# A change to a kernel

A Trainium2 kernel in raw Bass. Each change is traced through the code before it is run; then its result is given, and at the end why.

## The inputs

The reference program's inputs, by name, type and shape:

~~~text
x: float32 [64, 64, 256]
cond_256: float32 [64, 64]
cond_64: float32 [64, 64]
mask_SxS_bk1: bool [64, 64]
L0_cond_input_basis: float32 [64, 256]
L0_cond_mode_to_rank: float32 [64, 64]
L0_cond_output_basis: float32 [64, 256]
L0_ffn_router_w: float32 [256, 8]
L0_ffn_router_b: float32 [8]
L0_ffn_W1: float32 [8, 256, 128]
L0_ffn_b1: float32 [8, 128]
L0_ffn_W2: float32 [8, 128, 256]
L0_ffn_b2: float32 [8, 256]
L1_cond_Wq: float32 [256, 256]
L1_cond_Wk: float32 [256, 256]
L1_cond_Wv: float32 [256, 256]
L1_cond_Wo: float32 [256, 256]
L1_cond_rms_scale: float32 [256]
L1_cond_Wc: float32 [512, 64]
L1_cond_bc: float32 [512]
L1_ffn_clip_x: float32 [1]
L1_ffn_clip_down: float32 [1]
L1_ffn_w_gate: float32 [704, 256]
L1_ffn_w_up: float32 [704, 256]
L1_ffn_w_down: float32 [256, 704]
~~~

## The kernel

This version passes the check below. Parts that the changes do not touch are left out, as marked.

~~~python
from contextlib import ExitStack
import concourse.bass as bass
from concourse import mybir
F32 = mybir.dt.float32
F32R = mybir.dt.float32r
BF16 = mybir.dt.bfloat16
U8 = mybir.dt.uint8
ALU = mybir.AluOpType
ACT = mybir.ActivationFunctionType
AX_X = mybir.AxisListType.X
RMAX = bass.bass_isa.ReduceOp.max
RADD = bass.bass_isa.ReduceOp.add
P = 128
D = 256
KT = D // P
BATCH = 64
SEQ = 64
TOK = BATCH * SEQ
CH = 512
CHUNKS = TOK // CH
CB = CH // SEQ
TILES = CH // P
R = 64
NE = 8
HEADS = 16
DH = D // HEADS
HH = HEADS // KT
HP = HH // 2
PAIRS = BATCH // 2
FF = 704
MT = -(-FF // P)
# ... lines 32 to 38 left out
class Order:
    def __init__(self, engine, sem, base=0):
        self.engine, self.sem, self.base, self.n = engine, sem, base, 0
    def add(self, instruction):
        self.n += 1
        instruction.then_inc(self.sem, 1)
        return self.n
# ... lines 46 to 50 left out
def need(engine, sem, value):
    if not isinstance(value, int) or value > 0:
        engine.wait_ge(sem, value)
# ... lines 54 to 57 left out
class Memory:
    def __init__(self, nc, scope, prefix):
        self.nc, self.scope, self.prefix = nc, scope, prefix
    def sb(self, name, shape, dt=F32):
        return self.scope.enter_context(self.nc.sbuf_tensor(self.prefix + name, shape, dt))
    def banks(self, n):
        return [self.scope.enter_context(self.nc.psum_tensor(f"{self.prefix}bank{i}", [P, CH], F32)) for i in range(n)]
    def sem(self, name):
        return self.scope.enter_context(self.nc.semaphore(self.prefix + name))
def prepare(nc, w, io):
    with ExitStack() as scope:
# ... lines 69 to 79 left out
        b2_pad = s.sb("b2_pad", [P, D])
        cond = s.sb("cond", [R, BATCH])
        wc_t = s.sb("wc_t", [R, 4, P])
        bc = s.sb("bc", [P, 4])
        rms_w = s.sb("rms_w", [P, KT])
        mask8 = s.sb("mask8", [P, SEQ], U8)
# ... lines 86 to 101 stand in the diff
        dve = s.sem("dve")
        gram_ready, row_ready, row_used = s.sem("gram_ready"), s.sem("row_ready"), s.sem("row_used")
        proj_ready, proj_scaled, proj_high, proj_low = (s.sem(n) for n in ("proj_ready", "proj_scaled", "proj_high", "proj_low"))
        fold_ready, fold_high, fold_used = s.sem("fold_ready"), s.sem("fold_high"), s.sem("fold_used")
        silu_ready, mod_ready = s.sem("silu_ready"), s.sem("mod_ready")
        inv_ready, shifted, ints_ready, turned, turned_used = (
            s.sem(n) for n in ("inv_ready", "shifted", "ints_ready", "turned", "turned_used"))
        chol_done, root_ready, m_turned, m_copied, q_ready, q_signed, q_turned = (
            s.sem(n) for n in ("chol_done", "root_ready", "m_turned", "m_copied", "q_ready", "q_signed", "q_turned"))
        ident = w["ident"]
        with nc.Block() as block:
            @block.sync
            def _(sp):
                sp.dma_start(raw[:, :], io["raw"]).then_inc(ld_chol, 16)
                sp.dma_start(ident[:, :], io["ident"]).then_inc(ld_chol, 16)
                sp.dma_start(w["below"][:, :], io["below"]).then_inc(ld_chol, 16)
                sp.dma_start(raw_t[:, :], io["raw_t"]).then_inc(ld_raw_t, 16)
                for i in range(2):
                    half = slice(i * R, (i + 1) * R)
                    sp.dma_start(ib_t[:, :, i, :], io["ib_t"]).then_inc(ld_proj, 16)
# ... lines 122 to 133 stand in the diff
                nc.gpsimd.memset(w["rb"][:, :], 0.0).then_inc(pads_set, 1)
                nc.gpsimd.memset(rw[:, :, :], 0.0).then_inc(pads_set, 1)
                nc.gpsimd.memset(rows_gu[:, MT - 1, :], 1.0).then_inc(pads_set, 1)
                nc.gpsimd.memset(rows_gu[:, 2 * MT - 1, :], 1.0).then_inc(pads_set, 1)
                nc.gpsimd.memset(int_d[:, :, FF:MT * P], 0.0).then_inc(pads_set, 1)
                nc.gpsimd.memset(w["magic"][:, :], MAGIC).then_inc(pads_set, 1)
                nc.gpsimd.memset(w["mask_pad"][:, :, :, :], 0.0).then_inc(pads_set, 1)
# ... lines 141 to 146 stand in the diff
                for i in range(2):
                    half = slice(i * R, (i + 1) * R)
                    act.dma_start(w["rank"][half, :], io["rank_t"]).then_inc(ld_const, 16)
# ... lines 150 to 156 stand in the diff
                act.dma_start(w["prio"][:, :], io["prio"]).then_inc(ld_const, 16)
                act.dma_start(cond[:, :], io["cond_t"]).then_inc(ld_mod, 16)
                act.dma_start(wc_t[:, :, :], io["wc_t"]).then_inc(ld_mod, 16)
                act.dma_start(bc[:, :], io["bc"]).then_inc(ld_mod, 16)
                act.dma_start(rms_w[:, :], io["rms_w"]).then_inc(ld_mod, 16)
                act.dma_start(w["clips"][:, :], io["clips"].partition_broadcast(P)).then_inc(ld_mod, 16)
                act.dma_start(rows_gu[:, 0:MT - 1, :], io["gate"]).then_inc(ld_ffn, 16)
                act.dma_start(rows_gu[0:TAIL, MT - 1, :], io["gate_tail"]).then_inc(ld_ffn, 16)
# ... lines 165 to 172 left out
                def fold(i):
                    act.wait_ge(fold_ready, i + 1)
                    n = P if i == 0 else CH
                    high = w["rw_high"][:, :] if i == 0 else w["w1_high"][:, (i - 1) * CH:i * CH]
                    nc.scalar.activation(high, bank[2 + i][:, 0:n], ACT.Copy).then_inc(fold_high, 1)
                for i in range(3):
                    project(i)
                    fold(i)
                act.wait_ge(ld_mod, 16 * 5)
# ... lines 182 to 187 stand in the diff
                        project(4)
                    nc.scalar.activation(rows_gu[:, i, :], rows_gu[:, i, :], ACT.Identity,
                                         scale=inv[:, i:i + 1], bias=w["magic"][:, 0:1]).then_inc(shifted, 1)
                for i in range(KT):
                    k = 2 * MT + i
                    nc.scalar.activation(rows_d[:, i, :], rows_d[:, i, :], ACT.Identity,
                                         scale=inv[:, k:k + 1], bias=w["magic"][:, 0:1]).then_inc(shifted, 1)
                def turned_copy(i):
                    act.wait_ge(turned, i + 1)
                    n = 1024 if i < 4 else 512
                    dst = w["gu_t"][:, i * 1024:i * 1024 + n] if i < 3 else w["down_t"][:, (i - 3) * 1024:(i - 3) * 1024 + n]
# ... lines 199 to 210 left out
            def _(pe):
# ... lines 212 to 236 left out
                def turn(i):
# ... lines 238 to 241 left out
                    for b in range(8 if i < 4 else 4):
                        n = 8 * i + b
                        if i < 3:
                            src = int_gu[:, n % (2 * MT), (n // (2 * MT)) * P:(n // (2 * MT) + 1) * P]
                        else:
                            n -= 24
                            src = int_d[:, n % KT, (n // KT) * P:(n // KT + 1) * P]
# ... lines 249 to 272 left out
            def _(v):
# ... lines 274 to 282 left out
                def low(c):
                    v.wait_ge(proj_high, c + 1)
                    part = w["hid"][R:P, c * CH:(c + 1) * CH]
                    nc.vector.tensor_tensor(part, proj[R:P, :], part.bitcast(F32), ALU.subtract).then_inc(proj_low, 1)
                def fold_low(i):
                    v.wait_ge(fold_high, i + 1)
                    n = P if i == 0 else CH
                    high = w["rw_high"][:, :] if i == 0 else w["w1_high"][:, (i - 1) * CH:i * CH]
# ... lines 291 to 301 left out
                def masks():
                    me.link(nc.vector.tensor_copy(maskf[:, :], mask8[:, :]))
                    me.add(nc.vector.tensor_scalar(w["mask_neg"][:, :], maskf[:, :], MASKED, None, ALU.mult))
                    me.link(nc.vector.tensor_reduce(count[:, 0:1], maskf[:, :], AX_X, ALU.add))
                    me.link(nc.vector.tensor_scalar(count[:, 0:1], count[:, 0:1], -1.0, float(SEQ), ALU.mult, ALU.add))
                    me.link(nc.vector.reciprocal(count[:, 1:2], count[:, 0:1]))
                    me.link(nc.vector.tensor_scalar(w["no_key"][:, :], count[:, 1:2], 0.0, None, ALU.mult))
                def side(j):
# ... lines 310 to 328 left out
                    if j in (38, 39):
                        i = j - 38
                        v.wait_ge(shifted, MT * (i + 1))
                        part = rows_gu[:, MT * i:MT * (i + 1), :]
# ... lines 333 to 344 left out
                nc.vector.scalar_tensor_tensor(elim[:, 0:R], ident[0:R, 0:R], EPS_GRAM, bank[0][0:R, 0:R],
                                               ALU.mult, ALU.add).then_inc(row_used, 1)
                me.wait()
                for j in range(R):
                    v.wait_ge(row_ready, j + 1)
                    if j == 2:
                        v.wait_ge(ld_const, 16 * 7)
# ... lines 352 to 358 stand in the diff
                        me.wait()
                        for g in (1, 3):
                            q = slice(32 * g, 32 * g + 32)
                            me.add(nc.vector.tensor_tensor(w["b2_high"][q, :], b2_pad[q, :],
                                                           w["b2_high"][q, :].bitcast(F32), ALU.subtract))
                    me.link(nc.vector.reciprocal(col[:, 0:1], bank[0][0:R, 0:1]))
                    me.link(nc.vector.scalar_tensor_tensor(col[:, 1:2], elim[:, j:j + 1], col[:, 0:1],
                                                           w["below"][:, j:j + 1], ALU.mult, ALU.mult))
# ... lines 367 to 389 left out
                high = w["mix_high"][:, :].rearrange("p (a r) -> p a r", a=2)
# ... lines 391 to 393 left out
def route(nc, w):
    with ExitStack() as scope:
# ... lines 396 to 407 left out
        with nc.Block() as block:
            @block.tensor
            def _(pe):
# ... lines 411 to 442 left out
            def _(act):
                def high(c):
# ... lines 445 to 461 left out
            def _(v):
                def scale(c, first):
# ... lines 464 to 470 left out
                    part = w["hid"][R:P, bass.ds(c * CH, CH)]
# ... lines 472 to 503 left out
                me.link(nc.vector.tensor_tensor(a[:, :, :], pick1[:, :, :], pick2[:, :, :], ALU.add))
                me.link(nc.vector.tensor_copy(w["gate_high"][:, :, :], a[:, :, :]))
                me.link(nc.vector.tensor_tensor(w["gate_low"][:, :, :], a[:, :, :], w["gate_high"][:, :, :].bitcast(F32), ALU.subtract))
def experts(nc, w):
    with ExitStack() as scope:
        s = Memory(nc, scope, "moe_")
        bank = s.banks(8)
# ... lines 511 to 668 stand in the diff
        bank = s.banks(8)
        score_bank, prob_bank, val_bank, proj_bank = bank[0:2], bank[2:4], bank[4:6], bank[6]
        q_s = s.sb("q_s", [P, KT, P])
        k_bd = s.sb("k_bd", [P, KT, 2, HH, SEQ])
        v_bd = s.sb("v_bd", [P, KT, 2, HP, 2, DH])
# ... lines 674 to 687 left out
        big = w["big"]
        q_all = big[:, 0:KT * TOK].rearrange("p (t k n) -> p t k n", t=PAIRS, k=KT)
        out_all = big[:, 0:KT * TOK].rearrange("p (t n) -> p t n", t=PAIRS)
        k_all = big[:, KT * TOK:2 * KT * TOK].rearrange("p (t k b n) -> p t k b n", t=PAIRS, k=KT, b=2)
        v_all = big[:, 2 * KT * TOK:3 * KT * TOK].rearrange("p (t b h d) -> p t b h d", t=PAIRS, b=2, d=DH)
# ... lines 693 to 710 left out
        with nc.Block() as block:
            @block.tensor
            def _(pe):
# ... lines 714 to 773 left out
            def _(v):
# ... lines 775 to 918 left out
        big = w["big"]
        out_all = big[:, 0:KT * TOK].rearrange("p (t n) -> p t n", t=PAIRS)
        xn = big[:, 2 * KT * TOK:3 * KT * TOK].rearrange("p (c k n) -> p c k n", c=CHUNKS, k=KT)
        def chunks(engine, body):
            body(0, 0)
            body(1, 1)
            with engine.Fori(1, CHUNKS // 2) as i:
                body(2 * i, 0)
                body(2 * i + 1, 1)
# ... lines 928 to 933 left out
                def body(c, k):
                    need(act, turned, (c - 1) * KT)
                    for t in range(TILES):
                        at = c * TILES + t
                        last = nc.scalar.activation(scaled[:, k, t, :], out_all[:, bass.ds(at, 1), :].rearrange("p a n -> p (a n)"),
                                                    ACT.Copy, scale=inv[:, bass.ds(at, 1)])
                    last.then_inc(scaled_ready, 1)
                chunks(act, body)
            @block.tensor
            def _(pe):
                def body(c, k):
                    pe.wait_ge(scaled_ready, c + 1)
                    for f in range(KT):
                        need(pe, gained_ready, (c - 2) * KT + f + 1)
                        for t in range(TILES):
                            last = nc.tensor.transpose(bank[2 * k + f][:, t * P:(t + 1) * P], scaled[:, k, t, f * P:(f + 1) * P],
                                                       w["ident"][:, :])
                        last.then_inc(turned, 1)
                chunks(pe, body)
# ... lines 953 to 963 left out
                def body(c, k):
                    for f in range(KT):
                        v.wait_ge(turned, c * KT + f + 1)
                        need(v, shifted, (c - 1) * KT + f + 1)
                        nc.vector.tensor_tensor(gained[:, f, :].rearrange("p (b t) -> p b t", t=SEQ),
                                                bank[2 * k + f][:, :].rearrange("p (b t) -> p b t", t=SEQ),
                                                bcast_last(w["gain"][:, f, bass.ds(c * CB, CB)], SEQ),
                                                ALU.mult).then_inc(gained_ready, 1)
                    v.wait_ge(shifted, (c + 1) * KT)
                    nc.vector.tensor_reduce(part_max[:, bass.ds(c, 1)], xn[:, bass.ds(c, 1), :, :].rearrange("p a k n -> p (a k n)"),
                                            AX_X, ALU.max, apply_absolute_value=True).then_inc(max_ready, 1)
# ... lines 975 to 982 left out
                def body(c, k):
                    for f in range(KT):
                        pool.wait_ge(gained_ready, c * KT + f + 1)
                        nc.gpsimd.tensor_tensor(xn[:, bass.ds(c, 1), f, :].rearrange("p a (b t) -> p (a b) t", t=SEQ),
                                                gained[:, f, :].rearrange("p (b t) -> p b t", t=SEQ),
                                                bcast_last(w["shift"][:, f, bass.ds(c * CB, CB)], SEQ),
                                                ALU.add).then_inc(shifted, 1)
# ... lines 990 to 997 left out
    at = slice(0, 2 * MT) if which == 0 else slice(2 * MT, 2 * MT + KT)
    me.link(nc.vector.tensor_scalar(w["out_scale"][:, at], w["row_scale"][:, at], scale, None, ALU.mult))
def ffn_in(nc, w):
    with ExitStack() as scope:
        s = Memory(nc, scope, "ffi_")
        bank = s.banks(6)
        gate_bank, up_bank = bank[0:3], bank[3:6]
# ... lines 1005 to 1013 left out
        big = w["big"]
# ... lines 1015 to 1020 left out
        def chunks(engine, body):
            body(0, 0)
            body(1, 1)
            with engine.Fori(1, CHUNKS // 2 - 1) as i:
                body(2 * i, 0)
                body(2 * i + 1, 1)
            body(CHUNKS - 2, 0)
            body(CHUNKS - 1, 1)
        with nc.Block() as block:
# ... lines 1030 to 1035 left out
                def body(c, k):
                    for i in range(MT):
                        act.wait_ge(gate_ready, c * MT + i + 1)
                        need(act, h_ready, c * MT + i - 2)
                        nc.scalar.activation(silu[0:rows(i), i % 3, :], gate_bank[i % 3][0:rows(i), :], ACT.Silu,
                                             scale=w["out_scale"][0:rows(i), i:i + 1]).then_inc(silu_ready, 1)
                        if i == 1 and live(c + 1):
                            quantise(c + 1)
# ... lines 1044 to 1046 left out
            def _(pe):
                def body(c, k):
                    pe.wait_ge(xq_ready, c + 1)
                    for i in range(MT):
                        for side, out, ready, used in ((0, gate_bank, gate_ready, silu_ready), (1, up_bank, up_ready, h_ready)):
                            need(pe, used, c * MT + i - 2)
                            for f in range(KT):
                                at = (f * 2 * MT + side * MT + i) * P
                                last = nc.tensor.matmul(out[i % 3][0:rows(i), :], w["gu_t"][:, at:at + rows(i)],
                                                        xq[:, k, f, :], start=f == 0, stop=f == KT - 1)
                            last.then_inc(ready, 1)
                chunks(pe, body)
            @block.vector
            def _(v):
# ... lines 1061 to 1090 left out
            def _(pool):
                pool.wait_ge(top_ready, 1)
                nc.gpsimd.partition_all_reduce(top[:, 1:2], top[:, 0:1], P, RMAX).then_inc(all_ready, 1)
def ffn_out(nc, w, out):
    with ExitStack() as scope:
# ... lines 1096 to 1105 left out
        def chunks(engine, body):
            body(0, 0, 0)
            body(1, 1, 0)
            with engine.Fori(1, CHUNKS // 2) as i:
                body(2 * i, 0, i)
                body(2 * i + 1, 1, i)
        with nc.Block() as block:
            @block.scalar
            def _(act):
                with act.Fori(0, CHUNKS) as c:
                    h = h_of(c)
                    nc.scalar.activation(h, h, ACT.Identity, scale=w["quant"][:, 3:4],
                                         bias=w["magic"][:, 0:1]).then_inc(magic_added, 1)
            @block.vector
            def _(v):
# ... lines 1121 to 1127 left out
                def finish(c, k, i):
                    need(v, stored[k], 16 * i)
                    for f in range(KT):
                        v.wait_ge(down_ready, c * KT + f + 1)
                        at = 2 * MT + f
# ... lines 1133 to 1148 left out
            def _(pe):
                def body(c, k, i):
                    pe.wait_ge(hq_ready, c + 1)
                    for f in range(KT):
                        need(pe, y_ready, (c - 2) * KT + f + 1)
                        for j in range(MT):
                            at = (j * KT + f) * P
                            last = nc.tensor.matmul(bank[2 * k + f][:, :], w["down_t"][:, at:at + P], hq[:, k, j, :],
                                                    start=j == 0, stop=j == MT - 1)
                        last.then_inc(down_ready, 1)
                chunks(pe, body)
            @block.sync
            def _(sp):
                def body(c, k, i):
                    sp.wait_ge(y_ready, (c + 1) * KT)
                    sp.dma_start(out[bass.ds(c, 1)].rearrange("a p k n -> p (a k) n"), y[:, k, :, :]).then_inc(stored[k], 16)
                chunks(sp, body)
                sp.wait_ge(stored[0], 16 * CHUNKS // 2)
                sp.wait_ge(stored[1], 16 * CHUNKS // 2)
# ... lines 1168 to 1176 stand in the diff
            "clips": m.sb("clips", [P, 2]),
            "quant": m.sb("quant", [P, 4]),
# ... lines 1179 to 1183 left out
            "mask_neg": m.sb("mask_neg", [P, SEQ], BF16),
# ... lines 1185 to 1188 left out
            "wo": m.sb("wo", [P, KT, D]),
        }
# ... lines 1191 to 1208 stand in the diff
                "spec": f.sb("spec", [P, BATCH]),
# ... lines 1210 to 1218 stand in the diff
            experts(nc, w)
        attention(nc, w)
# ... lines 1221 to 1223 left out
def kernel(**inputs):
    import numpy as np
    import concourse.bacc as bacc
    from concourse.bass_utils import run_bass_kernel_spmd
    a = {name: np.asarray(value) for name, value in inputs.items()}
    def tiles(x):
        return x.reshape(-1, P, x.shape[-1]).transpose(1, 0, 2)
# ... lines 1231 to 1239 stand in the diff
        "rank_t": a["cond_64"].T,
        "raw": a["L0_cond_mode_to_rank"],
# ... lines 1242 to 1245 left out
        "rb": a["L0_ffn_router_b"].reshape(NE, 1),
# ... lines 1247 to 1250 left out
        "wq": tiles(a["L1_cond_Wq"].T),
        "wk": tiles(a["L1_cond_Wk"].T),
        "wv": tiles(a["L1_cond_Wv"].T),
# ... lines 1254 to 1258 left out
        "clips": np.concatenate([a["L1_ffn_clip_x"], a["L1_ffn_clip_down"]]),
        "gate": tiles(gate[:main]),
        "gate_tail": gate[main:],
        "up": tiles(up[:main]),
        "up_tail": up[main:],
        "down": tiles(a["L1_ffn_w_down"]),
        "ident": np.eye(P, dtype=np.float32),
# ... lines 1266 to 1272 stand in the diff
    io = {name[3:]: nc.dram_tensor(name, v.shape, mybir.dt.from_np(v.dtype), kind="ExternalInput").ap()
          for name, v in arrays.items()}
    out = nc.dram_tensor("out", (CHUNKS, P, KT, CH), F32, kind="ExternalOutput").ap()
    build(nc, io, out)
    r = run_bass_kernel_spmd(nc, [arrays], core_ids=[0])
    y = r.results[0]["out"]
    return y.transpose(0, 3, 2, 1).reshape(BATCH, SEQ, D)
~~~

## The check

Each version is built for the chip and then run in the instruction-level simulator with its race detector on. The run must end, and the outputs must be finite and agree with the reference within bounds. A version can fail by a data race, a semaphore race, a deadlock, NaN or inf, wrong values, a read of memory that it has not written, or a refusal by the build. The simulator fills memory that was never written with NaN and refuses most reads of bytes that still belong to an earlier tile.

## Change 1, to the kernel above

~~~diff
--- before.py
+++ after.py
@@ -86,16 +86,19 @@
         maskf = s.sb("maskf", [P, SEQ])
         count = s.sb("count", [P, 2])
         w1 = w["big"][:, 9216:9216 + KT * NE * P].rearrange("p (k n) -> p k n", k=KT)
-        select = w["big"][:, 11264:11264 + NE * P]
+        select = s.sb("select", [P, NE])
         rw = w["big"][:, 12288:12288 + KT * P].rearrange("p (k n) -> p k n", k=KT)
         rows_gu = w["big"][:, 0:2 * MT * D].rearrange("p (m h) -> p m h", h=D)
         rows_d = w["big"][:, 4096:4096 + KT * FF].rearrange("p (m h) -> p m h", h=FF)
         int_gu = w["big"][:, 6144:6144 + MT * D].bitcast(BF16).rearrange("p (m h) -> p m h", h=D)
         int_d = w["big"][:, 8192:8192 + MT * P].bitcast(BF16).rearrange("p (m i) -> p m i", m=KT)
+        w2_raw = w["big"][:, 16384:16384 + NE * D].rearrange("p (n d) -> p n d", n=NE)
+        qkv_raw = w["big"][:, 18432:18432 + 3 * KT * D].rearrange("p (i k n) -> p i k n", i=3, k=KT)
         absmax = s.sb("absmax", [P, 2 * MT + KT])
         inv = s.sb("inv", [P, 2 * MT + KT])
         ld_chol, ld_const, ld_proj, ld_fold = s.sem("ld_chol"), s.sem("ld_const"), s.sem("ld_proj"), s.sem("ld_fold")
-        ld_raw_t, ld_b2 = s.sem("ld_raw_t"), s.sem("ld_b2")
+        ld_raw_t, ld_b2, ld_split = s.sem("ld_raw_t"), s.sem("ld_b2"), s.sem("ld_split")
+        split_high, split_low = s.sem("split_high"), s.sem("split_low")
         ld_mod, ld_ffn, ld_late = s.sem("ld_mod"), s.sem("ld_ffn"), s.sem("ld_late")
         ld_x = [s.sem(f"ld_x{c}") for c in range(CHUNKS)]
         pads_set, b2_set = s.sem("pads_set"), s.sem("b2_set")
@@ -122,12 +125,11 @@
                     sp.dma_start(w["spec"][half, :], io["cond_t"]).then_inc(ld_proj, 16)
                 for c in range(CHUNKS):
                     sp.dma_start(w["x"][:, :, c * CH:(c + 1) * CH], io["x"][c]).then_inc(ld_x[c], 16)
-                sp.dma_start(w["wq"][:, :, :], io["wq"]).then_inc(ld_late, 16)
-                sp.dma_start(w["wk"][:, :, :], io["wk"]).then_inc(ld_late, 16)
-                sp.dma_start(w["wv"][:, :, :], io["wv"]).then_inc(ld_late, 16)
+                sp.dma_start(w2_raw, io["w2"]).then_inc(ld_split, 16)
+                for i, name in enumerate(("wq", "wk", "wv")):
+                    sp.dma_start(qkv_raw[:, i, :, :], io[name]).then_inc(ld_split, 16)
                 sp.dma_start(w["wo"][:, :, :], io["wo"]).then_inc(ld_late, 16)
-                sp.dma_start(w["w2"][:, :, :], io["w2"]).then_inc(ld_late, 16)
-                sp.wait_ge(ld_late, 16 * 5)
+                sp.wait_ge(ld_late, 16)
             @block.gpsimd
             def _(pool):
                 nc.gpsimd.memset(b2_pad[:, :], 0.0).then_inc(b2_set, 1)
@@ -141,6 +143,13 @@
                 pool.wait_ge(b2_set, 1)
                 for g in range(4):
                     pool.dma_start(b2_pad[32 * g:32 * g + NE, :], io["b2"]).then_inc(ld_b2, 16)
+                pool.wait_ge(split_high, 1)
+                nc.gpsimd.tensor_tensor(w["w2_low"][:, :, :], w2_raw, w["w2_high"][:, :, :].bitcast(F32),
+                                        ALU.subtract).then_inc(split_low, 1)
+                for i, name in enumerate(("wq", "wk", "wv")):
+                    pool.wait_ge(split_high, 2 + i)
+                    nc.gpsimd.tensor_tensor(w[name][:, 1, :, :], qkv_raw[:, i, :, :], w[name][:, 0, :, :].bitcast(F32),
+                                            ALU.subtract).then_inc(split_low, 1)
             @block.scalar
             def _(act):
                 act.wait_ge(pads_set, 7)
@@ -150,7 +159,7 @@
                     act.dma_start(ob_t[:, :, i, :], io["ob_t"]).then_inc(ld_fold, 16)
                 act.dma_start(rw[:, :, 0:NE], io["rw"]).then_inc(ld_fold, 16)
                 act.dma_start(w1[:, :, :], io["w1"]).then_inc(ld_fold, 16)
-                act.dma_start(select, io["select"]).then_inc(ld_const, 16)
+                act.dma_start(select[:, :], io["select"]).then_inc(ld_const, 16)
                 act.dma_start(w["rb"][0:NE, :], io["rb"]).then_inc(ld_const, 16)
                 act.dma_start(w["b1"][:, :], io["b1"]).then_inc(ld_const, 16)
                 act.dma_start(w["heads"][:, :], io["heads"]).then_inc(ld_const, 16)
@@ -182,6 +191,10 @@
                 nc.scalar.activation(cond[:, :], cond[:, :], ACT.Silu).then_inc(silu_ready, 1)
                 nc.scalar.activation(w["clips"][:, :], w["clips"][:, :], ACT.Sigmoid).then_inc(silu_ready, 1)
                 project(3)
+                act.wait_ge(ld_split, 16 * 4)
+                nc.scalar.activation(w["w2_high"][:, :, :], w2_raw, ACT.Copy).then_inc(split_high, 1)
+                for i, name in enumerate(("wq", "wk", "wv")):
+                    nc.scalar.activation(w[name][:, 0, :, :], qkv_raw[:, i, :, :], ACT.Copy).then_inc(split_high, 1)
                 act.wait_ge(inv_ready, 1)
                 for i in range(2 * MT):
                     if i == MT:
@@ -352,7 +365,7 @@
                         v.wait_ge(ld_b2, 16 * 4)
                         v.wait_ge(ld_raw_t, 16)
                         v.wait_ge(ld_proj, 16 * 4)
-                        me.add(nc.vector.tensor_copy(w["select"][:, :, :].rearrange("p n m -> p (n m)"), select))
+                        me.add(nc.vector.tensor_copy(w["select"][:, :], select[:, :]))
                     if j == 3:
                         me.add(nc.vector.tensor_copy(w["b2_high"][:, :], b2_pad[:, :]))
                     if j == 4:
@@ -511,158 +524,216 @@
         out_bank, h1_bank, gate_bank, qkv_bank = bank[0:2], bank[2:4], bank[4:6], bank[6:8]
         gate_t = s.sb("gate_t", [P, CH], F32R)
         act_h = s.sb("act_h", [P, 2, CH])
-        gated = s.sb("gated", [P, 2, CH])
-        x2 = s.sb("x2", [P, KT, CH])
-        names = ("mask_ready", "mask_turned", "gate_copied", "h1_ready", "h1_used", "act_ready", "gate_ready",
-                 "gated_ready", "gated_used", "out_ready", "x2_ready", "x2_kept", "qkv_ready", "qk_copied", "v_copied")
-        (mask_ready, mask_turned, gate_copied, h1_ready, h1_used, act_ready, gate_ready,
-         gated_ready, gated_used, out_ready, x2_ready, x2_kept, qkv_ready, qk_copied, v_copied) = (s.sem(n) for n in names)
+        high, low = s.sb("high", [P, 2, CH], F32R), s.sb("low", [P, 2, CH], F32R)
+        x2_high, x2_low = s.sb("x2_high", [P, KT, CH], F32R), s.sb("x2_low", [P, KT, CH], F32R)
+        names = ("mask_ready", "mask_turned", "gate_copied", "h1_ready", "act_ready", "gate_ready", "gated_ready",
+                 "high_ready", "low_ready", "gated_used", "out_ready", "x2_ready", "x2_high_ready", "x2_low_ready",
+                 "qkv_ready", "qk_copied", "v_copied")
+        (mask_ready, mask_turned, gate_copied, h1_ready, act_ready, gate_ready, gated_ready,
+         high_ready, low_ready, gated_used, out_ready, x2_ready, x2_high_ready, x2_low_ready,
+         qkv_ready, qk_copied, v_copied) = (s.sem(n) for n in names)
         big = w["big"]
         q_all = big[:, 0:KT * TOK].rearrange("p (t k n) -> p t k n", t=PAIRS, k=KT)
         k_all = big[:, KT * TOK:2 * KT * TOK].rearrange("p (t k n) -> p t k n", t=PAIRS, k=KT)
         v_all = big[:, 2 * KT * TOK:3 * KT * TOK].rearrange("p (t b h d) -> p t b h d", t=PAIRS, b=2, d=DH)
-        def main_loop(engine, body):
+        AHEAD = 3
+        VG = 2
+        def chunks(engine, body):
             body(0, True, True)
-            body(1, False, True)
-            with engine.Fori(2, CHUNKS) as c:
+            with engine.Fori(1, CHUNKS - 1) as c:
                 body(c, False, True)
-            body(CHUNKS, False, False)
+            body(CHUNKS - 1, False, False)
+        def ahead(c, n, more, do):
+            if n + AHEAD < NE:
+                do(c, n + AHEAD)
+            elif more:
+                do(c + 1, n + AHEAD - NE)
         with nc.Block() as block:
             @block.tensor
             def _(pe):
-                def h1(c, n):
+                def mask_turn(c):
+                    pe.wait_ge(mask_ready, c + 1)
+                    need(pe, qk_copied, (c - 2) * 4 + 3)
+                    for t in range(TILES):
+                        last = nc.tensor.transpose(qkv_bank[0][:, t * P:(t + 1) * P],
+                                                   w["mask_pad"][:, t, :, :].rearrange("p g n -> p (g n)"), w["ident"][:, :])
+                    last.then_inc(mask_turned, 1)
+                def first_layer(c, n):
                     need(pe, act_ready, c * NE + n - 1)
                     rhs = w["hid"][:, bass.ds(c * CH, CH)]
                     nc.tensor.matmul(h1_bank[n % 2][:, :], w["w1_high"][:, n * P:(n + 1) * P], rhs, start=True, stop=False)
                     nc.tensor.matmul(h1_bank[n % 2][:, :], w["w1_low"][:, n * P:(n + 1) * P], rhs,
                                      start=False, stop=True).then_inc(h1_ready, 1)
-                def gate(c, n):
                     if n == 0:
                         pe.wait_ge(gate_copied, c + 1)
                     need(pe, gated_ready, c * NE + n - 1)
-                    nc.tensor.matmul(gate_bank[n % 2][:, :], w["select"][:, n, :], gate_t[:, :],
+                    nc.tensor.matmul(gate_bank[n % 2][:, :], w["select"][:, n:n + 1].to_broadcast([P, P]), gate_t[:, :],
                                      start=True, stop=True).then_inc(gate_ready, 1)
-                def w2(c, n):
-                    if n == 0:
-                        need(pe, x2_ready, c * KT)
-                    pe.wait_ge(gated_ready, c * NE + n + 1)
+                def bias(c):
                     for f in range(KT):
-                        last = nc.tensor.matmul(out_bank[f][:, :], w["w2"][:, n, f * P:(f + 1) * P], gated[:, n % 2, :],
-                                                start=n == 0, stop=False, skip_group_check=True)
-                    last.then_inc(gated_used, 1)
-                def qkv(c, more):
-                    pe.wait_ge(x2_ready, c * KT + KT)
-                    for i in range(6):
-                        if more and i == 0:
-                            pe.wait_ge(gate_copied, c + 2)
-                        elif i == 0:
-                            need(pe, v_copied, c * 2 - 1)
-                        if i == 1:
-                            need(pe, v_copied, c * 2)
-                        if 2 <= i:
-                            pe.wait_ge(qk_copied, c * 4 + i - 1)
+                        need(pe, x2_ready, (c - 1) * KT + f + 1)
+                        nc.tensor.matmul(out_bank[f][:, :], w["b2_high"][:, f * P:(f + 1) * P], gate_t[:, :],
+                                         start=True, stop=False, skip_group_check=True)
+                def second_layer(c, n):
+                    pe.wait_ge(low_ready, c * NE + n + 1)
+                    for f in range(KT):
+                        cols = slice(f * P, (f + 1) * P)
+                        for weight, rows in ((w["w2_high"], high), (w["w2_high"], low), (w["w2_low"], high)):
+                            last = nc.tensor.matmul(out_bank[f][:, :], weight[:, n, cols], rows[:, n % 2, :], start=False,
+                                                    stop=n == NE - 1 and weight is w["w2_low"], skip_group_check=True)
+                        if n == NE - 1:
+                            last.then_inc(out_ready, 1)
+                    nc.tensor.sem_inc(gated_used, 1) if n == NE - 1 else last.then_inc(gated_used, 1)
+                def qkv(c, i):
+                    if i == 0:
+                        pe.wait_ge(x2_low_ready, c * KT + KT)
+                        need(pe, gate_copied, c + 2)
+                    if i == 1:
+                        need(pe, qk_copied, c * 4)
+                    if 2 <= i < 4:
+                        pe.wait_ge(v_copied, c * 2 + i - 1)
+                    if i >= 4:
+                        pe.wait_ge(qk_copied, c * 4 + i - 3)
+                    passes = ((0, x2_high), (0, x2_low), (1, x2_high))
+                    if i < VG:
+                        for t in range(2):
+                            at = (2 * i + t) * P
+                            for k in range(KT):
+                                for part, x2 in passes:
+                                    last = nc.tensor.matmul(qkv_bank[i % 2][:, t * D:(t + 1) * D], x2[:, k, at:at + P],
+                                                            w["wv"][:, part, k, :], start=k == 0 and x2 is x2_high and part == 0,
+                                                            stop=k == KT - 1 and part == 1)
+                    else:
+                        weight = (w["wq"], w["wk"])[(i - VG) // 2]
                         for k in range(KT):
-                            if i < 4:
-                                weight = (w["wq"], w["wk"])[i // 2]
-                                last = nc.tensor.matmul(qkv_bank[i % 2][:, :], weight[:, k, (i % 2) * P:(i % 2 + 1) * P],
-                                                        x2[:, k, :], start=k == 0, stop=k == KT - 1)
-                        if i >= 4:
-                            for t in range(2):
-                                for k in range(KT):
-                                    at = (2 * (i - 4) + t) * P
-                                    last = nc.tensor.matmul(qkv_bank[i % 2][:, t * D:(t + 1) * D], x2[:, k, at:at + P],
-                                                            w["wv"][:, k, :], start=k == 0, stop=k == KT - 1)
-                        last.then_inc(qkv_ready, 1)
+                            for part, x2 in passes:
+                                last = nc.tensor.matmul(qkv_bank[i % 2][:, :], weight[:, part, k, (i % 2) * P:(i % 2 + 1) * P],
+                                                        x2[:, k, :], start=k == 0 and x2 is x2_high and part == 0,
+                                                        stop=k == KT - 1 and part == 1)
+                    last.then_inc(qkv_ready, 1)
                 def body(c, first, more):
-                    if more:
-                        pe.wait_ge(mask_ready, c + 1)
-                        need(pe, v_copied, (c - 1) * 2)
-                        for t in range(TILES):
-                            last = nc.tensor.transpose(qkv_bank[0][:, t * P:(t + 1) * P],
-                                                       w["mask_pad"][:, t, :, :].rearrange("p g n -> p (g n)"), w["ident"][:, :])
-                        last.then_inc(mask_turned, 1)
-                        h1(c, 0)
-                        h1(c, 1)
-                    if not first:
-                        qkv(c - 1, more)
-                    if more:
-                        gate(c, 0)
-                        gate(c, 1)
-                        for n in range(NE):
-                            w2(c, n)
-                            if n + 2 < NE:
-                                h1(c, n + 2)
-                                gate(c, n + 2)
-                        for f in range(KT):
-                            last = nc.tensor.matmul(out_bank[f][:, :], w["b2_high"][:, f * P:(f + 1) * P], gate_t[:, :],
-                                                    start=False, stop=True, skip_group_check=True)
-                        last.then_inc(out_ready, 1)
-                main_loop(pe, body)
+                    bias(c)
+                    for n in range(NE):
+                        second_layer(c, n)
+                        if n == 5 and more:
+                            mask_turn(c + 1)
+                        if n < 6 and not first:
+                            qkv(c - 1, n)
+                        ahead(c, n, more, first_layer)
+                mask_turn(0)
+                for n in range(AHEAD):
+                    first_layer(0, n)
+                chunks(pe, body)
+                for i in range(6):
+                    qkv(CHUNKS - 1, i)
             @block.scalar
             def _(act):
-                def body(c, first, more):
-                    if more:
-                        act.wait_ge(mask_turned, c + 1)
-                        need(act, out_ready, c)
-                        nc.scalar.activation(gate_t[:, :], qkv_bank[0][:, :], ACT.Copy).then_inc(gate_copied, 1)
-                        gelu(c, 0)
-                        gelu(c, 1)
-                    if not first:
-                        for i in range(4):
-                            act.wait_ge(qkv_ready, (c - 1) * 6 + i + 1)
-                            dst = (q_all, k_all)[i // 2][:, bass.ds((c - 1) * TILES, TILES), i % 2, :]
-                            nc.scalar.activation(dst, qkv_bank[i % 2][:, :].rearrange("p (t n) -> p t n", n=P),
-                                                 ACT.Copy).then_inc(qk_copied, 1)
-                    if more:
-                        for n in range(2, NE):
-                            gelu(c, n)
+                def gates(c):
+                    act.wait_ge(mask_turned, c + 1)
+                    need(act, gate_ready, c * NE)
+                    nc.scalar.activation(gate_t[:, :], qkv_bank[0][:, :], ACT.Copy).then_inc(gate_copied, 1)
+                def high_part(c, n):
+                    act.wait_ge(gated_ready, c * NE + n + 1)
+                    need(act, gated_used, c * NE + n - 1)
+                    nc.scalar.activation(high[:, n % 2, :], act_h[:, n % 2, :], ACT.Copy).then_inc(high_ready, 1)
                 def gelu(c, n):
                     act.wait_ge(h1_ready, c * NE + n + 1)
-                    need(act, gated_ready, c * NE + n - 1)
+                    need(act, low_ready, c * NE + n - 1)
                     nc.scalar.activation(act_h[:, n % 2, :], h1_bank[n % 2][:, :], ACT.Gelu,
                                          bias=w["b1"][:, n:n + 1]).then_inc(act_ready, 1)
-                main_loop(act, body)
+                    if n > 0:
+                        high_part(c, n - 1)
+                    elif not isinstance(c, int) or c > 0:
+                        high_part(c - 1, NE - 1)
+                def x2_part(c):
+                    for f in range(KT):
+                        act.wait_ge(x2_ready, c * KT + f + 1)
+                        need(act, qkv_ready, c * 6)
+                        nc.scalar.activation(x2_high[:, f, :], w["x"][:, f, bass.ds(c * CH, CH)],
+                                             ACT.Copy).then_inc(x2_high_ready, 1)
+                def copy(c, i):
+                    act.wait_ge(qkv_ready, c * 6 + i + 1)
+                    dst = (q_all, k_all)[(i - VG) // 2][:, bass.ds(c * TILES, TILES), i % 2, :]
+                    nc.scalar.activation(dst, qkv_bank[i % 2][:, :].rearrange("p (t n) -> p t n", n=P),
+                                         ACT.Copy).then_inc(qk_copied, 1)
+                def body(c, first, more):
+                    for n in range(NE):
+                        if n == 5 and more:
+                            gates(c + 1)
+                        if VG <= n < 6 and not first:
+                            copy(c - 1, n)
+                        ahead(c, n, more, gelu)
+                        if n + AHEAD == NE and not more:
+                            high_part(c, NE - 1)
+                    x2_part(c)
+                gates(0)
+                for n in range(AHEAD):
+                    gelu(0, n)
+                chunks(act, body)
+                for i in range(VG, 6):
+                    copy(CHUNKS - 1, i)
             @block.vector
             def _(v):
+                def low_part(c, n):
+                    v.wait_ge(high_ready, c * NE + n + 1)
+                    need(v, gated_used, c * NE + n - 1)
+                    nc.vector.tensor_tensor(low[:, n % 2, :], act_h[:, n % 2, :], high[:, n % 2, :].bitcast(F32),
+                                            ALU.subtract).then_inc(low_ready, 1)
+                def weigh(c, n):
+                    v.wait_ge(act_ready, c * NE + n + 1)
+                    v.wait_ge(gate_ready, c * NE + n + 1)
+                    nc.vector.tensor_tensor(act_h[:, n % 2, :], act_h[:, n % 2, :], gate_bank[n % 2][:, :],
+                                            ALU.mult).then_inc(gated_ready, 1)
+                    if n > 0:
+                        low_part(c, n - 1)
+                    elif not isinstance(c, int) or c > 0:
+                        low_part(c - 1, NE - 1)
+                def add(c):
+                    for f in range(KT):
+                        v.wait_ge(out_ready, c * KT + f + 1)
+                        x = w["x"][:, f, bass.ds(c * CH, CH)]
+                        nc.vector.tensor_tensor(x, out_bank[f][:, :], x, ALU.add).then_inc(x2_ready, 1)
+                def x2_part(c):
+                    for f in range(KT):
+                        v.wait_ge(x2_high_ready, c * KT + f + 1)
+                        v.wait_ge(x2_ready, c * KT + f + 1)
+                        nc.vector.tensor_tensor(x2_low[:, f, :], w["x"][:, f, bass.ds(c * CH, CH)],
+                                                x2_high[:, f, :].bitcast(F32), ALU.subtract).then_inc(x2_low_ready, 1)
+                def copy(c, i):
+                    v.wait_ge(qkv_ready, c * 6 + i + 1)
+                    src = qkv_bank[i % 2][:, :].rearrange("p (t h j d) -> p t h j d", t=2, j=2, d=DH)
+                    for b in range(2):
+                        for j in range(2):
+                            dst = v_all[j * SEQ:(j + 1) * SEQ, bass.ds(c * TILES + 2 * i, 2), b, :, :]
+                            last = nc.vector.tensor_copy(dst, src[b * SEQ:(b + 1) * SEQ, :, :, j, :])
+                    last.then_inc(v_copied, 1)
+                def body(c, first, more):
+                    for n in range(NE):
+                        if n < VG and not first:
+                            copy(c - 1, n)
+                        if n == NE - 1:
+                            add(c)
+                        ahead(c, n, more, weigh)
+                        if n + AHEAD == NE and not more:
+                            low_part(c, NE - 1)
+                    x2_part(c)
+                for n in range(AHEAD):
+                    weigh(0, n)
+                chunks(v, body)
+                for i in range(VG):
+                    copy(CHUNKS - 1, i)
+            @block.gpsimd
+            def _(pool):
                 def masks(c):
-                    need(v, mask_turned, c)
+                    need(pool, mask_turned, c)
                     for part, g in ((w["gate_high"], 0), (w["gate_low"], 2)):
                         src = part[:, bass.ds(c * TILES, TILES), :].bitcast(F32)
                         for i in range(2):
-                            last = nc.vector.tensor_copy(w["mask_pad"][:, :, g + i, 0:NE], src)
+                            last = nc.gpsimd.tensor_copy(w["mask_pad"][:, :, g + i, 0:NE], src)
                     last.then_inc(mask_ready, 1)
-                def body(c, first, more):
-                    if more:
-                        masks(c)
-                    if not first:
-                        for i in range(2):
-                            v.wait_ge(qkv_ready, (c - 1) * 6 + 5 + i)
-                            src = qkv_bank[i % 2][:, :].rearrange("p (t h j d) -> p t h j d", t=2, j=2, d=DH)
-                            for b in range(2):
-                                for j in range(2):
-                                    dst = v_all[j * SEQ:(j + 1) * SEQ, bass.ds((c - 1) * TILES + 2 * i, 2), b, :, :]
-                                    last = nc.vector.tensor_copy(dst, src[b * SEQ:(b + 1) * SEQ, :, :, j, :])
-                            last.then_inc(v_copied, 1)
-                    if more:
-                        for n in range(NE):
-                            v.wait_ge(act_ready, c * NE + n + 1)
-                            v.wait_ge(gate_ready, c * NE + n + 1)
-                            need(v, gated_used, c * NE + n - 1)
-                            nc.vector.tensor_tensor(gated[:, n % 2, :], act_h[:, n % 2, :], gate_bank[n % 2][:, :],
-                                                    ALU.mult).then_inc(gated_ready, 1)
-                        v.wait_ge(out_ready, c + 1)
-                        if not first:
-                            v.wait_ge(qkv_ready, c * 6)
-                            v.wait_ge(x2_kept, c)
-                        for f in range(KT):
-                            nc.vector.tensor_tensor(x2[:, f, :], out_bank[f][:, :], w["x"][:, f, bass.ds(c * CH, CH)],
-                                                    ALU.add).then_inc(x2_ready, 1)
-                main_loop(v, body)
-            @block.gpsimd
-            def _(pool):
-                with pool.Fori(0, CHUNKS) as c:
-                    pool.wait_ge(x2_ready, c * KT + KT)
-                    nc.gpsimd.tensor_copy(w["x"][:, :, bass.ds(c * CH, CH)], x2[:, :, :]).then_inc(x2_kept, 1)
+                masks(0)
+                with pool.Fori(1, CHUNKS) as c:
+                    masks(c)
 def attention(nc, w):
     with ExitStack() as scope:
         s = Memory(nc, scope, "att_")
@@ -1168,9 +1239,12 @@
 def build(nc, io, out):
     with ExitStack() as whole:
         m = Memory(nc, whole, "")
+        x_all = m.sb("x_all", [P, KT, TOK])
+        big = m.sb("big", [P, CHUNKS * MT * CH])
+        big_end = nc.sbuf_base
         w = {
-            "x": m.sb("x_all", [P, KT, TOK]),
-            "big": m.sb("big", [P, CHUNKS * MT * CH]),
+            "x": x_all,
+            "big": big,
             "ident": m.sb("ident", [P, P]),
             "ident_b": m.sb("ident_b", [P, P], BF16),
             "magic": m.sb("magic", [P, 1]),
@@ -1191,18 +1265,19 @@
         with ExitStack() as first:
             f = Memory(nc, first, "")
             w |= {
-                "hid": f.sb("hid", [P, TOK], F32R),
+                "hid": nc.alloc_sbuf_tensor_at("hid", [P, TOK], F32R, offset=big_end - 4 * TOK),
                 "mix_high": f.sb("mix_high", [P, P], F32R),
                 "mix_low": f.sb("mix_low", [P, P], F32R),
                 "rw_high": f.sb("rw_high", [P, P], F32R),
                 "rw_low": f.sb("rw_low", [P, P], F32R),
                 "w1_high": f.sb("w1_high", [P, NE * P], F32R),
                 "w1_low": f.sb("w1_low", [P, NE * P], F32R),
-                "w2": f.sb("w2", [P, NE, D]),
+                "w2_high": f.sb("w2_high", [P, NE, D], F32R),
+                "w2_low": f.sb("w2_low", [P, NE, D], F32R),
                 "b1": f.sb("b1", [P, NE]),
                 "rb": f.sb("rb", [P, 1]),
                 "b2_high": f.sb("b2_high", [P, D], F32R),
-                "select": f.sb("select", [P, NE, P], F32R),
+                "select": f.sb("select", [P, NE], F32R),
                 "gate_high": f.sb("gate_high", [P, CHUNKS * TILES, NE], F32R),
                 "gate_low": f.sb("gate_low", [P, CHUNKS * TILES, NE], F32R),
                 "mask_pad": f.sb("mask_pad", [P, TILES, 4, 32]),
@@ -1210,9 +1285,9 @@
                 "rank": f.sb("rank", [P, BATCH]),
                 "prio": f.sb("prio", [P, NE]),
                 "below": f.sb("below", [R, R]),
-                "wq": f.sb("wq", [P, KT, D]),
-                "wk": f.sb("wk", [P, KT, D]),
-                "wv": f.sb("wv", [P, KT, D]),
+                "wq": f.sb("wq", [P, 2, KT, D], F32R),
+                "wk": f.sb("wk", [P, 2, KT, D], F32R),
+                "wv": f.sb("wv", [P, 2, KT, D], F32R),
             }
             prepare(nc, w, io)
             route(nc, w)
@@ -1231,9 +1306,9 @@
     main = (MT - 1) * P
     gate, up = a["L1_ffn_w_gate"], a["L1_ffn_w_up"]
     row = np.arange(P)
-    select = np.zeros((P, NE, P), np.float32)
+    select = np.zeros((P, NE), np.float32)
     for n in range(NE):
-        select[[n, 64 + n], n, :] = 1.0
+        select[[n, 64 + n], n] = 1.0
     arrays = {
         "x": a["x"].reshape(CHUNKS, CH, KT, P).transpose(0, 3, 2, 1),
         "cond_t": a["cond_256"].T,
@@ -1266,7 +1341,7 @@
         "below": -np.tril(np.ones((R, R), np.float32), -1),
         "heads": (row[:, None] // DH == np.arange(HH)[None, :]).astype(np.float32),
         "prio": np.ascontiguousarray(np.broadcast_to(np.arange(NE, 0, -1, dtype=np.float32), (P, NE))),
-        "select": select.reshape(P, NE * P),
+        "select": select,
     }
     nc = bacc.Bacc("TRN2", target_bir_lowering=False, num_devices=1)
     arrays = {f"in_{name}": np.ascontiguousarray(value) for name, value in arrays.items()}
~~~

### Trace

1. Hunks in order.
- prepare buffers: `select` becomes [P, NE]; new views `w2_raw` (`big` columns 16384 to 18431) and `qkv_raw` (18432 to 19967); semaphores `ld_split`, `split_high`, `split_low`.
- Sync: w2, wq, wk, wv load into the raw views; `ld_late` counts `wo` only.
- GpSimd: four subtractions write the low parts.
- ScalarE: smaller `select` DMA; four copies write the high parts.
- VectorE: `select` copy.
- experts: new pipeline with AHEAD = 3, buffers `high`, `low`, `x2_high`, `x2_low`, `act_h` weighed in place, masks on GpSimd.
- build: `hid` is placed on the last 16 KiB of `big`; weights double.
- Host: `select` shrinks.

2. Placement. MT = 6, so `big` has 8·6·512 = 24576 columns. `hid` covers columns 20480 to 24575. The raw views end at 19967, so prepare has no overlap. `v_all` covers 16384 to 24575, at 256 columns per pair and 1024 per chunk. Chunk c of `v_all` for c ≥ 4 therefore lands on `hid` chunks 2(c−4) and 2(c−4)+1. For c = 7 these are `hid` chunks 6 and 7. `copy(c, i)` waits on `qkv_ready`, and `qkv(c)` comes after `first_layer(c, 7)` in TensorE order. The Trainium skill (PSUM — Partial Sum Buffer) states that matmuls start and complete in program order, so those `hid` reads are finished by then.

3. Prepare waits. `ld_split` reaches 64 after four DMAs, and ScalarE waits for exactly `16 * 4`. GpSimd waits `split_high` ≥ 1 for w2 and ≥ 2, 3, 4 for wq, wk, wv, which matches the order of the copies. No printed line waits on `split_low`; its readers are in a later block, and what orders blocks is not printed. `ld_const` keeps its number of DMAs.

4. Can the prologue deadlock with three items ahead and two slots? TensorE `first_layer(0,2)` needs `act_ready` ≥ 1 and `gated_ready` ≥ 1. ScalarE runs gelu0, gelu1, high0, then gelu2, which needs `low_ready` ≥ 1. VectorE runs weigh0, weigh1, low0, where low0 needs `high_ready` ≥ 1. Each wait is met in turn. `second_layer(0,0)` needs only low0. High2 needs `gated_used` ≥ 1, which that call gives. The chain advances.

5. `gate_t`: who reads it last before `gates(c+1)` overwrites it? In body c, step n = 4 issues `first_layer(c,7)`, which brings `gate_ready` to (c+1)·8. `gates(c+1)` waits for `need(act, gate_ready, c * NE)` with its own c, that same value. `bias(c)` reads `gate_t` at the start of body c, earlier in matmul order. `bias(c+1)` follows `first_layer(c+1,0)`, which waited for `gate_copied` ≥ c+2. Both directions are covered.

6. `qkv_bank[0]` under `mask_turn(c+1)` at n = 5 of body c. The last writer is `qkv(c−1,4)`, whose copy is the third `qk_copied` increment of that chunk, value (c−1)·4+3. The wait is `(c - 2) * 4 + 3` with argument c+1, the same number. For c = 1 it is 3. On ScalarE, `copy(0,4)` sits at n = 4, ahead of `gates(2)` at n = 5, so no cycle forms here.

7. The wait in `qkv(c, 0)`: `need(pe, gate_copied, c + 2)`. It protects `qkv_bank[0]` against the read in `gates(c+1)`. The increments of `gate_copied` are `gates(0)` in the prologue and `gates(c + 1)` under `if n == 5 and more`. `chunks` passes `more` as True for c = 0 to 6 and False for c = 7. That gives gates(0) to gates(7), eight increments, and a final value of 8.
- `qkv(0,0)` in body 1 needs 2: given by gates(1) in body 0.
- `qkv(3,0)` in body 4 needs 5: given by gates(4).
- `qkv(6,0)` in body 7 needs 8: given by gates(7) in body 6.
- The epilogue `for i in range(6): qkv(CHUNKS - 1, i)` calls `qkv(7,0)`, which needs 7+2 = 9.

`need` skips only integer values ≤ 0, so the wait for 9 is emitted. The removed code guarded this wait with `if more and i == 0`; the new function has no such guard. After its chunk loop ScalarE runs only `copy(7, i)`, which increments `qk_copied`. Nothing raises `gate_copied` past 8. TensorE stops there for ever, and ScalarE and VectorE then stop on `qkv_ready` ≥ 45 and ≥ 43.

8. Is something met earlier? First the VectorE order at n = 7: `add(c)` comes before `weigh(c+1,2)`. `add(c)` needs `out_ready`, which needs `second_layer(c,7)` and `low_ready` ≥ c·8+8. Low(c,7) is issued inside `weigh(c+1,0)` at n = 5, or by the explicit tail call when `more` is False. No cycle. ScalarE `gelu(c+1,2)` needs low(c+1,0), issued in `weigh(c+1,1)` at n = 6, and `h1_ready` from TensorE step n = 7. `x2_part(c)` follows it. The order holds.

9. `gated_used` at n = 7. `nc.tensor.sem_inc(gated_used, 1)` is not attached to a matmul. The Trainium skill (PSUM — Partial Sum Buffer) warns that an increment on a sequencer-only instruction can fire while earlier engine instructions are still in flight. For c = 0 it gives value 8. The waiter is `high_part(1,1)`, with 8+1−1 = 8, which overwrites `high[:, 1]`, read by `second_layer(0,7)`. Its other wait is `gated_ready` ≥ 10, from `weigh(1,1)`, which needs the gate matmul of `first_layer(1,1)`, issued at n = 6, before `second_layer(0,7)`. That wait does not cover the reads. `high_part(1,1)` is called inside `gelu(1,2)`, though, which first waits for `h1_ready` ≥ 11. That increment sits on a matmul of `first_layer(1,2)`, issued after `second_layer(0,7)`. `low_part(1,1)` waits for `high_ready` ≥ 10 and inherits the order. The data race is closed for c = 0 to 6; for c = 7 no later write exists. How the builder treats `sem_inc` is not printed.

10. The x2 buffers. ScalarE `x2_part(c)` waits for `qkv_ready` ≥ c·6, all of `qkv(c−1)`, before it overwrites `x2_high`. VectorE's `x2_low` write waits for `x2_high_ready` and inherits it. `qkv(c,0)` waits for `x2_low_ready` ≥ 2c+2. `bias(c)` waits for `x2_ready` ≥ (c−1)·2+f+1, the add that read `out_bank[f]`.

11. Bank reuse in `qkv`: i = 1 needs `qk_copied` ≥ 4c (copy(c−1,5), bank 1); i = 2, 3 need `v_copied` 2c+1, 2c+2; i = 4, 5 need `qk_copied` 4c+1, 4c+2. Each matches the previous reader. In the v groups, t = 0 finishes accumulating before t = 1 starts in the same bank.

12. Operands. GpSimd touches only SBUF. `weigh` and `add` take one PSUM input each. `mask_pad` is rewritten after `mask_turned` ≥ c. Space: persistent weights grow about 14 KiB, `select` shrinks about 4 KiB, `hid` frees 16 KiB, and the experts buffers grow 8 KiB; the total cannot be formed from the printed lines. The broadcast stationary operand `to_broadcast([P, P])` and float32r outputs on GpSimd: the Trainium skill does not say.

13. Weighing. The wait for `gate_copied` ≥ 9 in step 7 cannot be met on any schedule. Before it, the printed lines show no certain fault. The aliasing of `hid` and `big`, the bare `sem_inc` and the new operand forms leave a possible refusal or race report that rests on unprinted behaviour. The forecast is a deadlock at the first epilogue `qkv` call.

Verdict before the run: it deadlocks (chance of passing: 3 in 100).

### Result

The version deadlocked.

~~~text
DeadlockException: Deadlock detected!
simulate(): machine quiescent with 52 timeline(s) still parked — deadlock:
  core 0 I-1711: parked on SemWait { wait: SyncWait { sync_type: semaphore, id: 160, ant_name: Some("moe_gate_copied"), wait_mode: sem_ge_imm, wait_value: Some(9), wait_reg: None }, receive_overhead_ns: 29 }
  core 0 I-1729: parked on 
~~~

## Trying a fix

Step 7 found this: `moe_gate_copied`, parked at 9 in I-1711, is the wait of `qkv(7,0)`; the message is cut at I-1729. The last chunk has no following gate copy, so the repair waits instead for bank 0's last reader, `copy(6,4)`: `qk_copied` 27.

~~~diff
--- before.py
+++ after.py
@@ -588,5 +588,8 @@
                     if i == 0:
                         pe.wait_ge(x2_low_ready, c * KT + KT)
-                        need(pe, gate_copied, c + 2)
+                        if isinstance(c, int) and c == CHUNKS - 1:
+                            pe.wait_ge(qk_copied, c * 4 - 1)
+                        else:
+                            need(pe, gate_copied, c + 2)
                     if i == 1:
                         need(pe, qk_copied, c * 4)
~~~

ScalarE reaches `qk_copied` 27 with `copy(6,4)` in body 7, before its epilogue, so `qkv(7,0)` can start and the remaining copies follow. Chunks 0 to 6 keep their wait. The patch adds no space. The deadlock may have hidden a later fault: the bare `sem_inc` on `gated_used`, the overlap of `hid` and `big`, or values in later phases. The exact counts make a pass likely. Chance of passing: 80 in 100.

The patched version passed the check.

The run confirms that the wait for 9 was the fault, and the check found no second failure behind it; the patched version was not run on a chip. It cures the fault: the last chunk now waits for a count that ScalarE reaches. The wait for 27 gives up no overlap, since `x2_low_ready` ≥ 16 already follows ScalarE's `x2_part(7)`, which comes after `copy(6,4)`.

## Why change 1 failed

The rule comes from the code: a wait above the total of all increments is never met. In the earlier kernel the guard `if more and i == 0` kept the wait off the last chunk, and `need(pe, v_copied, c * 2 - 1)` took its place there.

A chip would hang too (not run): the Trainium skill (Debugging Trainium Hangs) names unsatisfiable semaphore waits as a cause of hangs.

The trace in hindsight. The forecast was right, by the right cause. Step 7 decided it, and its 45 and 43 recount correctly.

Step 3 left open what orders the blocks. Step 9 closed the data race through `h1_ready` and left open how the builder treats `sem_inc`; step 12 left the space total open. The patched version keeps `hid` on `big`, the bare `sem_inc`, `to_broadcast([P, P])` and the float32r outputs on GpSimd, and it passes: the build accepts them, the space fits and the race detector reports nothing. On a chip these are not run.

To carry over. Evaluate each wait whose count grows with the index, such as `c + 2`, at the last index that issues it, and compare it with the total number of increments, leaving out those that a guard such as `more` skips.
